# A change to a kernel

A Trainium2 kernel in raw Bass. Each change is traced through the code before it is run; then its result is given, and at the end why.

## The inputs

From the reference program:

~~~python
kernel_name = 'mk_prb_d1_jaxref_r2_3a6c15'
~~~

The reference program's inputs, by name, type and shape:

~~~text
L0_attn_x: float32 [4, 2048, 512]
L0_attn_Wqkv: float32 [512, 1536]
L0_attn_conv_w: float32 [512, 32, 4]
L0_attn_conv_b: float32 [512]
L0_attn_null_k: float32 [1, 1, 512]
L0_attn_null_v: float32 [1, 1, 512]
L0_attn_W_out: float32 [512, 512]
L0_attn_b_out: float32 [512]
L0_ffn_router_w: float32 [64, 512]
L0_ffn_e_bias: float32 [64]
L0_ffn_gate_w: float32 [64, 512, 256]
L0_ffn_up_w: float32 [64, 512, 256]
L0_ffn_down_w: float32 [64, 256, 512]
L0_ffn_sh_gate_w: float32 [512, 1024]
L0_ffn_sh_up_w: float32 [512, 1024]
L0_ffn_sh_down_w: float32 [1024, 512]
~~~

## The kernel

This version passes the check below. Parts that the changes do not touch are left out, as marked.

~~~python
from contextlib import ExitStack
import numpy as np
import concourse.bass as bass
from concourse import mybir
F32 = mybir.dt.float32
F32R = mybir.dt.float32r
BF16 = mybir.dt.bfloat16
I32 = mybir.dt.int32
ALU = mybir.AluOpType
ACT = mybir.ActivationFunctionType
AX = mybir.AxisListType.X
P = 128
BATCH, SEQ, DIM = 4, 2048, 512
TOK = BATCH * SEQ
HEADS, DH, CF = 16, 32, 4
NC = SEQ // CF
DC = DIM // P
HPC = P // DH
EXPERTS, TOPK, GROUPS, TOPG = 64, 8, 8, 4
# ... lines 20 to 24 left out
TB = 512
TPB = TB // P
NSTEP = TOK // TB
NTILE = TOK // P
CPB = TB // CF
RB = 256
RT = RB // P
# ... lines 32 to 35 left out
def hold(eng, sem, value, passed):
    eng.wait_ge(sem, value)
    eng.sem_inc(passed, 1)
class Steps:
    def __init__(self, eng, sem, base, passed=None):
        self.eng, self.sem, self.base, self.passed, self.n = eng, sem, base, passed, 0
# ... lines 42 to 47 left out
    def hold(self):
        hold(self.eng, self.sem, self.base + self.n, self.passed)
def opener(nc, ctx, tag=""):
    def sb(name, shape, dt=F32):
        return ctx.enter_context(nc.sbuf_tensor(tag + name, shape, dt))
# ... lines 53 to 67 left out
SLOTS = 12
HALF = HSH // 2
HJ = HALF // P
KM = 3 * DH + 2 * HPC
KN = KM + 2 * HPC
NG = NTILE // 4
GU_UNITS = 3
GOPS = 13
class Early:
    def __init__(self, nc, ctx):
        sb, _, sem = opener(nc, ctx, "ab_")
        self.q = sb("q", [KN, HPC, QC], F32R)
        self.kc = sb("kc", [KM, HPC, NC], F32R)
        self.vc = sb("vc", [P, NC // P, P])
# ... lines 82 to 84 left out
        self.head_rows = sb("head_rows", [KM, HPC])
        self.mask = sb("mask", [P, NC])
        self.ident = sb("ident", [P, P])
        self.raw = sb("raw", [P, 2 * DC * P])
        self.heads_in = sem("heads_in")
        self.loaded = sem("loaded")
    def load(self, sp, t, scratch):
        sp.dma_start(self.head_rows[3 * DH:KM, :], t["head_rows"]).then_inc(self.heads_in, 16)
        sp.dma_start(scratch[0:KN, 0, 0:P], t["null_heads"]).then_inc(self.heads_in, 16)
        sp.dma_start(self.mask[:, :], t["key_mask"]).then_inc(self.loaded, 16)
        sp.dma_start(self.nullv[:, :], t["null_v_col"]).then_inc(self.loaded, 16)
        for i, part in enumerate(("hi", "hi", "lo")):
            sp.dma_start(self.q[i * DH:(i + 1) * DH, :, :].bitcast(F32),
# ... lines 98 to 104 stand in the diff
                         src[:, 0:P].rearrange("(k p) n -> p k n", p=P)).then_inc(self.loaded, 16)
    def place_heads(self, dve, kc):
        return dve.tensor_copy(kc[3 * DH:KM, :, :], self.head_rows[3 * DH:KM, :, None].broadcast_to([2 * HPC, HPC, NC]))
    def prepare(self, dve, scratch):
# ... lines 109 to 118 stand in the diff
        sb, ps, sem = opener(nc, ctx)
        wraw = [sb(f"a_wraw{i}", [P, DC, DIM]) for i in range(2)]
# ... lines 121 to 129 stand in the diff
        trif = sb("a_trif", [P, P])
        tri = sb("a_tri", [P, P], BF16)
        ones = sb("a_ones", [P, P], BF16)
        before = sb("a_before", [P, GROUPS, GROUPS])
        mhalf = sb("a_mhalf", [P, TPB])
        x = sb("a_x", [P, TPB, DIM])
        xn = sb("a_xn", [P, TPB, DIM])
        xT = sb("a_xT", [P, DC, TB])
        xT_hi = sb("a_xT_hi", [P, DC, TB], F32R)
        xT_lo = sb("a_xT_lo", [P, DC, TB], F32R)
        qs = sb("a_qs", [P, DC, TB])
# ... lines 141 to 148 stand in the diff
        ve = sb("a_ve", [P, TPB])
        y0 = sb("a_y0", [P, TPB])
        ya = sb("a_ya", [P, TPB])
        yb = sb("a_yb", [P, TPB])
        rstd = sb("a_rstd", [P, TPB])
# ... lines 154 to 183 left out
        bank = [ps(f"a_bank{i}", [P, 512]) for i in range(8)]
# ... lines 185 to 188 left out
        late_w_in = sem("a_late_w_in")
# ... lines 190 to 192 left out
        passed = t["passed"]
# ... lines 194 to 210 left out
        kc_out = sem("a_kc_out")
        vc_out = sem("a_vc_out")
# ... lines 213 to 215 left out
        spare_zeroed = sem("a_spare_zeroed")
        spare_out = sem("a_spare_out")
        blank_ready = sem("a_blank_ready")
        cnt_out = sem("a_cnt_out")
        filled = {k: sem(f"a_filled_{k}") for k in A_PER}
# ... lines 221 to 227 stand in the diff
            def load_x(s):
                sp.dma_start(x[:, :, :], t["x"][bass.ds(s * TB, TB), :].rearrange("(i p) c -> p i c", p=P))\
                    .then_inc(x_in, 16)
            def load_wq(i):
# ... lines 232 to 239 stand in the diff
            sp.dma_start(wrt[:, :, 0:EXPERTS], t["router_t"].rearrange("(k p) n -> p k n", p=P)).then_inc(w_in, 16)
# ... lines 241 to 247 stand in the diff
                hold(sp, xn_ready, (s + 1) * TPB, passed)
                if not last:
                    load_x(s + 1)
                sp.dma_start(t["xn"][bass.ds(s * TB, TB), :].rearrange("(i p) c -> p i c", p=P), xn[:, :, :])\
                    .then_inc(xn_out, 16)
            def step(s, ahead, last):
                if not ahead:
                    sp.wait_ge(q_out, 32 * s)
                    sp.wait_ge(kc_out, 32 * s)
                    sp.wait_ge(vc_out, 16 * s)
                    sp.wait_ge(wq_lo_ready, 3)
                    early.load(sp, t, wraw[0])
                hold(sp, xT_lo_ready, (s + 1) * DC, passed)
                for dst, src in ((t["xT_hi"], xT_hi), (t["xT_lo"], xT_lo)):
                    sp.dma_start(dst[:, :, bass.ds(s * TB, TB)].rearrange("c p n -> p c n"), src[:, :, :].bitcast(F32))\
                        .then_inc(xT_out, 16)
                if ahead:
                    next_x(s + 1, last)
                hold(sp, q_split, s * 2 + 2, passed)
                for dst, src in ((t["q_lo"], qs[:, :, :]), (t["q_hi"], q_hi[:, :, :].bitcast(F32))):
# ... lines 268 to 274 stand in the diff
                hold(sp, emptied["pos"], nth("pos", s, 0), passed)
                sp.dma_start(t["pos"][:, bass.ds(s * TPB * EXPERTS, TPB * EXPERTS)],
                             posm[:, :, :].rearrange("p a e -> p (a e)")).then_inc(pos_out, 16)
                hold(sp, w8_ready, s + 1, passed)
                sp.dma_start(t["w8"][:, bass.ds(s * TPB * TOPK, TPB * TOPK)], w8[:, :, :].rearrange("p a k -> p (a k)"))\
                    .then_inc(w8_out, 16)
            sp.wait_ge(spare_zeroed, 1)
            for dst in (t["xn"], t["base0"]):
                sp.dma_start(dst[TOK:TOK + P, :], spare[:, :]).then_inc(spare_out, 16)
            def clear(s):
                sp.dma_start(t["base1"][bass.ds(s * TB, TB), :].rearrange("(i p) c -> p i c", p=P),
                             spare[:, None, :].broadcast_to([P, TPB, DIM])).then_inc(spare_out, 16)
            sp.dma_start(t["base1"][TOK:TOK + P, :], spare[:, :]).then_inc(spare_out, 16)
# ... lines 288 to 300 left out
            sp.wait_ge(early.loaded, 16 * 11)
        @block.gpsimd
        def _(pool):
            pool.memset(blank[:, :, 1], 0).then_inc(blank_ready, 1)
            pool.iota(blank[:, :, 0], pattern=[[0, NCOL]], base=TOK, channel_multiplier=1).then_inc(blank_ready, 1)
            pool.wait_ge(w_in, 16 * NLOADS)
            def inv_sqrt(s):
                pool.wait_ge(var_ready, s + 1)
                pool.tensor_tensor(y0[:, :], ve[:, :], mhalf[:, :], ALU.pow).then_inc(pow_ready, 1)
            def split(ready, count, x, hi, done, s):
                hold(pool, ready, count, passed)
                pool.tensor_copy(hi[:, :, :], x[:, :, :]).then_inc(done, 1)
                pool.wait_ge(done, s * 2 + 1)
                pool.tensor_tensor(x[:, :, :], x[:, :, :], hi[:, :, :].bitcast(F32), ALU.subtract).then_inc(done, 1)
# ... lines 315 to 323 left out
        def _(act):
            def turned(s):
                for k in range(DC):
                    act.wait_ge(filled["xT"], nth("xT", s, k))
                    act.copy(xT[:, k, :], bank[k][:, :]).then_inc(emptied["xT"], 1)
            def split_x(s, first):
                if not first:
                    act.wait_ge(filled["qkv"], nth("qkv", s - 1, 11))
                    act.wait_ge(xT_out, 32 * s)
                act.wait_ge(emptied["xT"], nth("xT", s, DC - 1))
                for k in range(DC):
                    act.copy(xT_hi[:, k, :], xT[:, k, :]).then_inc(xT_hi_ready, 1)
            def step(s, first, last):
                act.wait_ge(filled["router"], nth("router", s, 0))
# ... lines 338 to 341 left out
                tiles = slice(s * TPB, (s + 1) * TPB) if isinstance(s, int) else bass.ds(s * TPB, TPB)
                act.copy(early.s_null[:, tiles, :], routed[:, :, EXPERTS:ROUTED]).then_inc(emptied["router"], 1)
                for i in range(12):
                    if i == 8 and not last:
                        turned(s + 1)
                    act.wait_ge(filled["qkv"], nth("qkv", s, i))
                    src = bank[RING_BANK[("qkv", i)]]
                    if i == 0 and not first:
                        act.wait_ge(q_out, 32 * s)
                    if i < 4:
                        act.copy(qs[:, i, :], src[:, :]).then_inc(emptied["qkv"], 1)
                    else:
                        dst = ks if i < 8 else vs
                        act.copy(dst[:, i % 4, :, :], src[:, :].rearrange("p (j c) -> p c j", c=CF))\
                            .then_inc(emptied["qkv"], 1)
# ... lines 357 to 368 stand in the diff
            act.wait_ge(w_in, 16 * NLOADS)
            turned(0)
            split_x(0, True)
            act.wait_ge(wq_in[2], 16)
            act.copy(wq_hi[:, :, 2 * DIM:3 * DIM], wraw[0][:, :, :]).then_inc(wq_hi_ready, 1)
# ... lines 374 to 378 left out
        def _(dve):
# ... lines 380 to 383 left out
            def layernorm(s, st, first):
# ... lines 385 to 401 left out
                if not first:
                    dve.wait_ge(filled["xT"], 4 * s)
# ... lines 404 to 407 left out
            def split_x(s):
                for k in range(DC):
                    dve.wait_ge(xT_hi_ready, nth("xT", s, k))
# ... lines 411 to 476 left out
            def pick(s, st, first):
# ... lines 478 to 489 left out
                for k in range(0, TOPK, 2):
# ... lines 491 to 499 left out
                    st.hold()
                dve.sem_inc(w8_ready, 1)
            def step(s, first, last):
                st = Steps(dve, dve_done, s * STEP_MARKS + LN_MARKS + 3, passed)
                if not last:
                    layernorm(s + 1, st, False)
                route(s, st, first)
# ... lines 507 to 517 stand in the diff
                    ptmp[:, :, :], pb[:, 0:TPB * EXPERTS].rearrange("p (a e) -> p a e", a=TPB), 1.0,
                    carry[:, None, :].broadcast_to([P, TPB, EXPERTS]), ALU.add, ALU.add))
                st.wait()
                st.mark(dve.tensor_tensor(posm[:, :, :], ptmp[:, :, :], sel[:, :, :], ALU.mult))
                st.mark(dve.tensor_tensor(carry[:, :], carry[:, :], pb[:, TPB * EXPERTS:(TPB + 1) * EXPERTS], ALU.add))
                st.wait()
                dve.sem_inc(emptied["pos"], 1)
                if last:
# ... lines 526 to 530 left out
            dve.wait_ge(w_in, 16 * NLOADS)
            s0 = Steps(dve, dve_done, 0, passed)
# ... lines 533 to 544 left out
            dve.tensor_reduce(wrt[:, :, EXPERTS:ROUTED], null_terms.rearrange("p k (h d) -> p k h d", d=DH), AX, ALU.add)\
# ... lines 546 to 555 left out
        @block.tensor
        def _(pe):
            def bank_free(kind, i, s, first):
                g = RING.index((kind, i))
                if g >= 4:
# ... lines 561 to 567 stand in the diff
                for k in range(DC):
                    if not first:
# ... lines 570 to 575 stand in the diff
            def step(s, first, last):
                b = bank_free("router", 0, s, first)
                pe.wait_ge(emptied["xT"], nth("xT", s, DC - 1))
                if first:
                    pe.wait_ge(null_w_ready, 1)
                for i in range(TPB):
                    for k in range(DC):
                        last_i = pe.matmul(b[:, i * ROUTED:(i + 1) * ROUTED], xT[:, k, i * P:(i + 1) * P], wrt[:, k, :],
                                           start=k == 0, stop=k == DC - 1)
                last_i.then_inc(filled["router"], 1)
                for m in range(12):
                    b = bank_free("qkv", m, s, first)
# ... lines 588 to 591 left out
                    cols = slice(m * P, (m + 1) * P)
                    for k in range(DC):
                        for n, (wt, xt) in enumerate(((wq_hi, xT_hi), (wq_hi, xT_lo), (wq_lo, xT_hi))):
                            last_i = pe.matmul(b[:, :], wt[:, k, cols], xt[:, k, :], start=k == 0 and n == 0,
                                               stop=k == DC - 1 and n == 2)
# ... lines 597 to 618 stand in the diff
                    dst = b[:, i * EXPERTS:(i + 1) * EXPERTS]
                    for n in range(min(i + 1, TPB)):
# ... lines 621 to 626 stand in the diff
            step(0, True, False)
            with pe.Fori(1, NSTEP - 1) as s:
                step(s, False, False)
            step(NSTEP - 1, False, True)
def stage_b(nc, t, early):
    ctx = ExitStack()
    with ctx:
        sb, ps, sem = opener(nc, ctx, "b_")
        q = [early.q] + [sb(f"q{r}", [KN, HPC, QC], F32R) for r in range(1, 3)]
        kc = [early.kc, sb("kc1", [KM, HPC, NC], F32R)]
        vc = [early.vc, sb("vc1", [P, NC // P, P])]
        null_heads, nullv, mask, ident = early.null_heads, early.nullv, early.mask, early.ident
        ones = sb("ones", [P, DH])
        mx = sb("mx", [P, QTC, HPC])
        nm = sb("nm", [P, QTC, KN], F32R)
        d_null = sb("d_null", [P, QTC, HPC])
# ... lines 643 to 661 left out
        pos = [sb(f"pos{r}", [P, 4, EXPERTS]) for r in range(2)]
# ... lines 663 to 688 left out
        kv_in = [sem(f"kv_in{r}") for r in range(2)]
# ... lines 690 to 772 left out
        def _(sp):
            def load_q(u):
# ... lines 775 to 779 left out
                for i, part in enumerate(("q_hi", "q_hi", "q_lo")):
                    sp.dma_start(q[r][i * DH:(i + 1) * DH, :, :].bitcast(F32),
                                 t[part][c, :, lo_:lo_ + QC].rearrange("(h r) n -> r h n", r=DH)).then_inc(q_in[r], 16)
            def load_kv(g):
                r, b, c = g % 2, g // DC, g % DC
                if g >= 2:
                    sp.wait_ge(t_filled, t_null((g - 1) * NCH - 1) + 1)
# ... lines 787 to 794 stand in the diff
            def load_raw(i):
                r = raw[i % 2]
                hf, j = i // 6, i % 6
                if i >= 2:
                    sp.wait_ge(w_lo_ready, i - 1)
                if j < HJ:
                    cols = slice(hf * HALF + j * P, hf * HALF + (j + 1) * P)
                    for a, src in enumerate((t["sh_gate"], t["sh_up"])):
                        sp.dma_start(r[:, a * DC * P:(a + 1) * DC * P].rearrange("p (k n) -> p k n", k=DC),
                                     src[:, cols].rearrange("(k p) n -> p k n", p=P)).then_inc(raw_in[i % 2], 16)
# ... lines 805 to 808 left out
            def load_xT(s):
# ... lines 810 to 812 left out
                for dst, src in ((xT_hi, t["xT_hi"]), (xT_lo, t["xT_lo"])):
                    sp.dma_start(dst[:, :, :].bitcast(F32), src[:, :, cols].rearrange("c p n -> p c n")).then_inc(xT_in, 16)
            def load_x(s):
                rows = slice(s % NSTEP * TB, (s % NSTEP + 1) * TB)
# ... lines 817 to 820 left out
            def store_x(s):
                rows = slice(s % NSTEP * TB, (s % NSTEP + 1) * TB)
                sp.wait_ge(y_emptied, TPB * (s + 1))
                sp.dma_start(t["base0"][rows, :].rearrange("(i p) c -> p i c", p=P), x[:, :, :]).then_inc(base_out, 16)
# ... lines 825 to 830 left out
            def load_group(g):
# ... lines 832 to 835 left out
                sp.dma_start(pos[r][:, :, :].rearrange("p a e -> p (a e)"), t["pos"][:, cols]).then_inc(group_in[r], 16)
            sp.sem_inc(q_in[0], 48)
            sp.sem_inc(kv_in[0], 64)
# ... lines 839 to 885 left out
        def _(pool):
# ... lines 887 to 893 left out
            def mask_diagonal(u):
                for h in range(HPC):
                    pool.wait_ge(t_emptied, t_index(u, u % NCH, h) + 1)
                    pool.affine_select(p_diag[:, h, :], p_diag[:, h, :], [[1, QC]], ALU.is_ge, 0.0, base=1 - CF,
                                       channel_multiplier=-CF).then_inc(masked, 1)
# ... lines 899 to 904 left out
            for u in range(NU):
# ... lines 906 to 908 left out
                g, part = (u - 1) // GU_UNITS - 1, (u - 1) % GU_UNITS
# ... lines 910 to 916 left out
        def _(act):
            def split_w(i):
# ... lines 919 to 924 left out
                act.copy(chunk((wgu_hi, wd_hi), i), raw[i % 2][:, :]).then_inc(w_hi_ready, 1)
# ... lines 926 to 929 left out
            def exponent(u, kt, h):
                i, n = t_index(u, kt, h), u % NCH
                act.wait_ge(t_filled, i + 1)
                if kt == n:
                    dst = p_diag
# ... lines 935 to 940 left out
                else:
                    c = past_index(u, kt)
                    dst = p_past[c % 2]
# ... lines 944 to 946 left out
                act.activation(dst[:, h, :], ps_t[i % 2][:, :], ACT.Exp, scale=SCALE).then_inc(t_emptied, 1)
# ... lines 948 to 960 left out
            def split_h(s, j):
# ... lines 962 to 964 left out
                act.copy(hT_hi[:, j, :], hT[:, :]).then_inc(h_hi_ready, 1)
# ... lines 966 to 998 left out
        def _(dve):
# ... lines 1000 to 1048 left out
            def invert(u, i):
                dve.wait_ge(den_ready, u + 1)
                part = den[:, i * P:(i + 1) * P]
# ... lines 1052 to 1072 left out
            def group(g, e):
                r = g % 2
                done = g * GOPS + e
# ... lines 1076 to 1142 left out
            for u in range(NU):
                s, gate = steps(u)
                for k in range(SLOTS):
# ... lines 1146 to 1189 left out
                    g, part = (u - 1) // GU_UNITS, (u - 1) % GU_UNITS
                    at = part * SLOTS + k
# ... lines 1192 to 1198 left out
        def _(pe):
# ... lines 1200 to 1210 left out
            def turn_max(u):
                pe.wait_ge(nm_ready, u + 1)
                pe.wait_ge(s_emptied, 16 * u + 15)
                for qt in range(QTC):
                    last = pe.transpose(s_bank(u, 16)[0:KN, qt * P:(qt + 1) * P], nm[:, qt, :].bitcast(F32), ident[:, :])
# ... lines 1216 to 1230 left out
            def values(u, kt):
                g, n = u // NCH, u % NCH
                if kt == n:
                    pe.wait_ge(masked, HPC * (u + 1))
                    src = p_diag
                    if u:
                        pe.wait_ge(od_emptied, u)
                else:
                    pe.wait_ge(t_emptied, t_index(u, kt, HPC - 1) + 1)
                    src = p_past[past_index(u, kt) % 2]
                first, stop = kt == n, kt == n - 1 or n == 0
                for h in range(HPC):
                    head = slice(h * DH, (h + 1) * DH)
                    last = pe.matmul(ps_o[head, :], vc[g % 2][:, kt, head], src[:, h, :], start=first, stop=stop)
                last.then_inc(pv_done, 1)
            def denominators(u):
# ... lines 1247 to 1253 left out
                src = p_sum if n else p_diag
                for h in range(HPC):
                    last = pe.matmul(ps_d[h * DH:(h + 1) * DH, :], ones[:, :], src[:, h, :], start=True, stop=True)
                last.then_inc(d_filled, 1)
            def gate_up(s, j, a, part):
                dst = ps_f[a]
# ... lines 1260 to 1273 left out
                for k in (2 * part, 2 * part + 1):
                    for n, (wt, xt) in enumerate(((wgu_hi, xT_hi), (wgu_hi, xT_lo), (wgu_lo, xT_hi))):
                        last = pe.matmul(dst[:, :], wt[:, j, a, k, :], xt[:, k, :], start=k == 0 and n == 0,
# ... lines 1277 to 1331 left out
        sb, _, sem = opener(nc, ctx, "ec_")
# ... lines 1333 to 1348 left out
        for dst, src in ((self.wout, t["wout_t"]), (self.dft, t["dft_d"])):
# ... lines 1350 to 1354 left out
        first, back = self.s[:, 0:quarter], self.s[:, quarter + 1:half + 1][:, ::-1]
# ... lines 1356 to 1370 left out
        for m, dst in enumerate(banks):
# ... lines 1372 to 1376 left out
        for m, src in enumerate(banks):
            act.wait_ge(self.w2_filled, m + 1)
            act.copy(self.w2[:, m, :], src[:, :]).then_inc(self.w2_ready, 1)
def stage_e(nc, t, ahead):
    ctx = ExitStack()
    with ctx:
        sb, ps, sem = opener(nc, ctx, "e_")
        HC = HID // P
        GU = 2 * DC * HID
        ident = sb("ident", [P, P])
# ... lines 1387 to 1405 left out
        rows = [sb(f"rows{s}", [P, RT, DIM]) for s in range(2)]
# ... lines 1407 to 1410 left out
        passed = t["passed"]
# ... lines 1412 to 1648 left out
        def _(pe):
            pe.sem_inc(y_filled, 4)
            pe.wait_ge(used_in, 32)
            def transposes(b, s, turn, first=False):
                hold(pe, gathered[s], (turn + 1) * 16 * RT, passed)
                for k in range(DC):
                    if k % 2 == 0 and not first:
                        pe.wait_ge(xT_lo_ready, b * 2 - 1 + k // 2)
                    for i in range(RT):
                        o = k % 2 * RB + i * P
                        last = pe.transpose(ps_t[k // 2][:, o:o + P], xg[s][:, i, k * P:(k + 1) * P], ident[:, :])
                    if k % 2:
                        last.then_inc(t_filled, 1)
            def gate_up(b, s):
                pe.wait_ge(gu_lo_ready, b + 1)
                pe.wait_ge(xT_lo_ready, b * 2 + 2)
                for kind, (dst, free, filled) in enumerate(((ps_g, g_emptied, g_filled), (ps_u, h_ready, u_filled))):
                    pe.wait_ge(free, b + 1)
                    for h in range(HC):
                        for k in range(DC):
                            w0, x0 = (kind * DC + k) * HID + h * P, k * RB
                            for n, (w, x) in enumerate(((wgu_hi, xT_hi), (wgu_hi, xT_lo), (wgu_lo, xT_hi))):
                                last = pe.matmul(dst[s][:, h * RB:(h + 1) * RB], w[s][:, w0:w0 + P], x[s][:, x0:x0 + RB],
                                                 start=k == 0 and n == 0, stop=k == DC - 1 and n == 2)
                    last.then_inc(filled, 1)
            def down(b, s):
                pe.wait_ge(d_lo_ready, b + 1)
                pe.wait_ge(h_lo_ready, b + 1)
                for i in range(RT):
                    pe.wait_ge(y_emptied, b * 2 + i + 1)
                    for h in range(HC):
                        h0 = h * RB + i * P
                        for n, (x, w) in enumerate(((hT_hi, wd_hi), (hT_hi, wd_lo), (hT_lo, wd_hi))):
                            last = pe.matmul(ps_y[i][:, :], x[s][:, h0:h0 + P], w[s][:, h * DIM:(h + 1) * DIM],
# ... lines 1683 to 1704 left out
def stage_c(nc, t, ahead):
    ctx = ExitStack()
    with ctx:
        sb, ps, sem = opener(nc, ctx, "c_")
        HALF_T = SEQ // 2
        Q4 = SEQ // 4
        HT = Q4 // P
        NCOS, NSIN = DIM // 2 + 1, DIM // 2 - 1
        MB = SEQ // 4 // P
        RING = 6
# ... lines 1715 to 1731 left out
        last = fold[0][0:1, :, :, :].rearrange("p a k n -> p (a k) n")
        bank = [ps(f"bank{i}", [P, 512]) for i in range(8)]
# ... lines 1734 to 1767 left out
        def unit(n):
            m, v, b = n // U, n // BATCH % 2, n % BATCH
            k1 = [b * SEQ + (m * P + p) * 2 + v for p in (0, P - 1)]
            rows = P - 1 if (m, v) == (0, 0) else P
# ... lines 1772 to 1780 left out
        def _(sp):
# ... lines 1782 to 1786 left out
            def load_rows(n):
                e = n % RING
                rows, a, b = unit(n)
# ... lines 1790 to 1792 left out
                else:
                    sp.wait_ge(out_done[e], stored(e, n // RING))
                for i, src in enumerate((t["base0"], t["base1"])):
                    o = i * 2 * DIM
                    sp.dma_start(cell[e][:, o:o + DIM], src[a, :]).then_inc(rows_in[e], 16)
                    sp.dma_start(cell[e][:, o + DIM:o + 2 * DIM], src[b, :]).then_inc(rows_in[e], 16)
# ... lines 1799 to 1819 left out
            for b in range(BATCH):
                row = b * SEQ + MID_ROW
                for i, src in enumerate((t["base0"], t["base1"])):
                    sp.dma_start(last[0:1, i * BATCH + b, :], src[row:row + 1, :]).then_inc(last_in, 16)
            for n in range(NU_):
                rows, a, b = unit(n)
# ... lines 1826 to 1831 left out
                else:
# ... lines 1833 to 1836 left out
                    sp.dma_start(t["out"][hi, :], down(n)[most:rows, :]).then_inc(out_done[e], 16)
# ... lines 1838 to 1840 left out
            for b in range(BATCH):
                row = b * SEQ + MID_ROW
                sp.dma_start(t["out"][row:row + 1, :], last[0:1, b, :]).then_inc(last_done, 16)
            for e in range(RING):
                sp.wait_ge(out_done[e], stored(e, len(range(e, NU_, RING))))
            sp.wait_ge(last_done, 16 * BATCH)
        @block.gpsimd
        def _(pool):
            for n in range(NU_):
                e = n % RING
                pool.wait_ge(rows_in[e], 64 * (n // RING + 1))
# ... lines 1852 to 1858 left out
        def _(pe):
            def bias_row():
                pe.wait_ge(const_in, 16 * 5)
                for k in range(DC):
                    last_i = pe.matmul(bank[4][DH:DH + 1, 0:NCOS], bcol[:, k:k + 1], dft[:, k, 0:NCOS], start=k == 0,
                                       stop=k == DC - 1)
                last_i.then_inc(bias_filled, 1)
            def project(b, v):
                for i in range(HT):
                    n = (b * 2 + v) * HT + i
                    dst = bank[n % 4]
                    if n >= 4:
                        pe.wait_ge(y_emptied, n - 3)
                    for part, c0, c1 in ((0, 0, NCOS), (1, NCOS, DIM)):
                        if i == 0:
                            pe.wait_ge(fold_ready[v], (b * DC + DC - 1) * 2 + part + 1)
                        for k in range(DC):
                            last_i = pe.matmul(dst[:, c0:c1], fold[v][:, part, k, i * P:(i + 1) * P], w2[:, k, c0:c1],
                                               start=k == 0, stop=k == DC - 1)
                    last_i.then_inc(y_filled, 1)
# ... lines 1879 to 1885 left out
            for k in range(DC):
                last_i = pe.matmul(bank[4][0:BATCH, 0:NCOS], mid[:, k, :], w2[:, k, 0:NCOS], start=k == 0, stop=k == DC - 1)
            last_i.then_inc(mid_filled, 1)
            def turn_rows(n):
# ... lines 1890 to 1892 left out
                pe.matmul(bank[n % 2][:, :], flip[:, :], turned[n % 2][:, :], start=True, stop=True).then_inc(r_filled, 1)
            pe.wait_ge(y_emptied, 2 * BATCH * HT)
            for n in range(NU_):
                m, v, b = n // U, n // BATCH % 2, n % BATCH
                dst = bank[4 + n % 4]
# ... lines 1898 to 1903 left out
                for a, c0, c1 in ((0, 0, NCOS), (1, NCOS, DIM)):
                    for k in range(HT):
                        last_i = pe.matmul(dst[:, c0:c1], tab[m][:, 2 * v + a, k, :], y[v][:, b * HT + k, c0:c1], start=k == 0,
                                           stop=k == HT - 1 and bool(a or v))
                    if not a and not v:
                        last_i = pe.matmul(dst[:, c0:c1], alt[:, b if m else BATCH + b, :], y_mid[:, :], start=False, stop=True)
                last_i.then_inc(pq_filled, 1)
# ... lines 1911 to 1913 left out
            for b in range(BATCH):
                pe.wait_ge(p_emptied, NU_)
                dst = bank[4 + b]
                for k in range(HT):
                    pe.matmul(dst[0:1, 0:NCOS], alt_p[:, :], y[0][:, b * HT + k, 0:NCOS], start=k == 0, stop=False)
                last_i = pe.matmul(dst[0:1, 0:NCOS], alt_last[:, b:b + 1], y_mid[:, :], start=False, stop=True)
            last_i.then_inc(last_filled, 1)
        @block.scalar
        def _(act):
            for n in range(2 * BATCH * HT):
# ... lines 1924 to 1930 left out
                act.copy(y[v][:, b * HT + i, :], bank[n % 4][:, :]).then_inc(y_emptied, 1)
            act.wait_ge(mid_filled, 1)
            act.copy(y_mid[0:BATCH, :], bank[4][0:BATCH, 0:NCOS]).then_inc(mid_emptied, 1)
            for n in range(NU_):
# ... lines 1935 to 1937 left out
                act.copy(qs[n % 2][:, 1:1 + NSIN], bank[4 + n % 4][:, NCOS:DIM]).then_inc(q_emptied, 1)
        @block.vector
        def _(dve):
            dve.memset(y_mid[:, :], 0.0)
            dve.memset(d[:, HALF_T:], 0.0)
            for r in range(2):
                last_i = dve.memset(qs[r][:, :], 0.0)
            last_i.then_inc(zeroed, 1)
            def sums(b):
                for k in range(DC):
# ... lines 1948 to 1950 left out
                    dve.wait_ge(att_in[i % RING], 16 * (i // RING + 1))
# ... lines 1952 to 1986 left out
            def rows_down(n):
                dve.wait_ge(r_filled, n + 1)
                dve.tensor_tensor(down(n), down(n), bank[n % 2][:, :], ALU.add).then_inc(out_ready, 1)
# ... lines 1990 to 1996 left out
            for b in range(BATCH):
                src = bank[4 + b]
                dve.tensor_tensor(last[:, b, 0:NCOS], last[:, b, 0:NCOS], src[0:1, 0:NCOS], ALU.add)
                last_i = dve.tensor_tensor(last[:, b, NCOS:DIM], last[:, b, NCOS:DIM], src[0:1, 1:1 + NSIN][:, ::-1], ALU.add)
            last_i.then_inc(last_ready, 1)
def internal(nc):
    def d(name, shape, dt=F32):
# ... lines 2004 to 2010 stand in the diff
def layout(L0_attn_x, L0_attn_Wqkv, L0_attn_conv_w, L0_attn_conv_b, L0_attn_null_k, L0_attn_null_v, L0_attn_W_out,
           L0_attn_b_out, L0_ffn_router_w, L0_ffn_e_bias, L0_ffn_gate_w, L0_ffn_up_w, L0_ffn_down_w, L0_ffn_sh_gate_w,
           L0_ffn_sh_up_w, L0_ffn_sh_down_w):
    def a(v):
        return np.ascontiguousarray(np.asarray(v, dtype=np.float32))
# ... lines 2016 to 2029 stand in the diff
        alt[b, :, b] = np.where(np.arange(P) % 2, -1.0, 1.0)
        alt_last[b, b] = 1
    alt[DH, 1, :, 0] = 1
    tt = np.arange(SEQ // 4 + 1, dtype=np.float64)[:, None]
    k1 = np.arange(SEQ // 2, dtype=np.float64)[None, :]
    ang = 2 * np.pi * ((tt * k1) % SEQ) / SEQ
    cos_t, sin_t = np.cos(ang), np.sin(ang)
    sin_t[-1] /= 2
    n4 = SEQ // 4
    trig = np.stack([cos_t[:n4, 0::2], sin_t[:n4, 0::2], cos_t[:n4, 1::2], sin_t[1:, 1::2]])
    trig = trig.reshape(4, n4 // P, P, n4 // P, P).transpose(3, 2, 0, 1, 4)
    late = np.where(np.arange(P)[:, None] >= CF * np.arange(P // CF)[None, :] + CF - 1, 0.0, -BIG)
    ee = np.arange(DIM, dtype=np.float64)[:, None]
# ... lines 2043 to 2050 stand in the diff
        b_out_col=np.ascontiguousarray(a(L0_attn_b_out).reshape(DC, P).T),
        router_t=np.ascontiguousarray(a(L0_ffn_router_w).T), e_bias_row=rows(L0_ffn_e_bias), e_number_row=rows(np.arange(1, EXPERTS + 1)),
        gate_w=a(L0_ffn_gate_w), up_w=a(L0_ffn_up_w), down_w=a(L0_ffn_down_w),
        sh_gate=a(L0_ffn_sh_gate_w), sh_up=a(L0_ffn_sh_up_w), sh_down=a(L0_ffn_sh_down_w),
        ident=np.eye(P, dtype=np.float32), tri=np.triu(np.ones((P, P), np.float32), 1), ones=np.ones((P, P), np.float32),
        before=np.ascontiguousarray(np.broadcast_to(np.tril(np.ones((GROUPS, GROUPS), np.float32), -1), (P, GROUPS, GROUPS))),
        bidx=np.arange(3 * P, dtype=np.float32).reshape(P, 3),
        mhalf=np.full((P, TPB), -0.5, np.float32),
        trig=np.ascontiguousarray(trig).astype(np.float32), alt=alt.reshape(DH + 1, 2 * BATCH, P), alt_last=alt_last,
        alt_p=np.where(np.arange(P) % 2, -1.0, 1.0).astype(np.float32)[:, None],
        flip=np.ascontiguousarray(np.eye(P, dtype=np.float32)[::-1]), dft_d=dft_d)
# ... lines 2062 to 2082 left out
~~~

## The check

Each version is built for the chip and then run in the instruction-level simulator with its race detector on. The run must end, and the outputs must be finite and agree with the reference within bounds. A version can fail by a data race, a semaphore race, a deadlock, NaN or inf, wrong values, a read of memory that it has not written, or a refusal by the build. The simulator fills memory that was never written with NaN and refuses most reads of bytes that still belong to an earlier tile.

## Change 1, to the kernel above

~~~diff
--- before.py
+++ after.py
@@ -98,7 +98,7 @@
                          t["q_" + part][0, :, 0:QC].rearrange("(h r) n -> r h n", r=DH)).then_inc(self.loaded, 16)
         for i, part in enumerate(("hi", "lo", "hi")):
             sp.dma_start(self.kc[i * DH:(i + 1) * DH, :, :].bitcast(F32),
-                         t["kc_" + part][0, :, 0:NC].rearrange("(h r) n -> r h n", r=DH)).then_inc(self.loaded, 16)
+                         t["kc_" + part][0:DH, :, 0:NC]).then_inc(self.loaded, 16)
         sp.dma_start(self.vc[:, :, :], t["vc"][0:NC, 0:P].rearrange("(n p) d -> p n d", p=P)).then_inc(self.loaded, 16)
         for a, src in enumerate((t["sh_gate"], t["sh_up"])):
             sp.dma_start(self.raw[:, a * DC * P:(a + 1) * DC * P].rearrange("p (k n) -> p k n", k=DC),
@@ -109,10 +109,11 @@
         dve.wait_ge(self.heads_in, 32)
         self.place_heads(dve, self.kc)
         dve.tensor_copy(self.null_heads[:, :], scratch[0:KN, 0, 0:P])
-RING = ([("router", 0)] + [("qkv", i) for i in range(12)] + [("kc", 0), ("vc", 0), ("pos", 0)])
+RING = ([("router", 0)] + [("qkv", i) for i in range(12)] + [("pos", 0), ("vc", 0)])
 RING_BANK = {g: 4 + i % 4 for i, g in enumerate(RING)}
+RING_LAST = {b: g for g, b in RING_BANK.items()}
 ROUTED = EXPERTS + HEADS
-A_PER = {"xT": 4, "router": 1, "qkv": 12, "kc": 1, "vc": 1, "pos": 1}
+A_PER = {"xT": 4, "router": 1, "qkv": 12, "kc": 1, "vt": 1, "vc": 1, "pos": 1}
 def stage_a(nc, t, early):
     ctx = ExitStack()
     with ctx:
@@ -121,9 +122,8 @@
         wq_hi = sb("a_wq_hi", [P, DC, 3 * DIM], F32R)
         wq_lo = sb("a_wq_lo", [P, DC, 3 * DIM], F32R)
         wrt = sb("a_wrt", [P, DC, ROUTED])
-        wconv = sb("a_wconv", [P, DC, CF, P])
-        kbias = sb("a_kbias", [P, DC])
-        vbias = sb("a_vbias", [P, DIM])
+        wconv = sb("a_wconv", [P, DC, CF, DH])
+        bias = sb("a_bias", [P, HPC])
         ebias = sb("a_ebias", [P, EXPERTS])
         number = sb("a_number", [P, EXPERTS])
         ident = early.ident
@@ -141,8 +141,9 @@
         q_hi = sb("a_q_hi", [P, DC, TB], F32R)
         ks = sb("a_ks", [P, DC, CF, CPB])
         vs = sb("a_vs", [P, DC, CF, CPB])
-        kcs = sb("a_kcs", [P, DC, CPB])
-        kc_hi = sb("a_kc_hi", [P, DC, CPB], F32R)
+        kcs = sb("a_kcs", [P, HPC, CPB])
+        kc_hi = sb("a_kc_hi", [P, HPC, CPB], F32R)
+        vT = sb("a_vT", [P, HPC, CPB])
         vcs = sb("a_vcs", [P, DIM])
         stats = sb("a_stats", [P, TPB, 6])
         mv = sb("a_mv", [P, TPB, 2])
@@ -221,7 +222,7 @@
         emptied = {k: sem(f"a_emptied_{k}") for k in A_PER}
         def nth(kind, step, i):
             return step * A_PER[kind] + i + 1
-        NLOADS = 10
+        NLOADS = 9
         block = ctx.enter_context(nc.Block())
         @block.sync
         def _(sp):
@@ -232,8 +233,8 @@
                 sp.dma_start(wraw[i % 2][:, :, :],
                              t["wqkv"][:, i * DIM:(i + 1) * DIM].rearrange("(k p) n -> p k n", p=P)).then_inc(wq_in[i], 16)
             load_x(0)
-            for dst, src in ((ident, t["ident"]), (trif, t["tri"]), (mhalf, t["mhalf"]), (kbias, t["conv_b_col"]),
-                             (vbias, t["conv_b_row"]), (ebias, t["e_bias_row"]), (number, t["e_number_row"])):
+            for dst, src in ((ident, t["ident"]), (trif, t["tri"]), (mhalf, t["mhalf"]), (bias, t["conv_b_col"]),
+                             (ebias, t["e_bias_row"]), (number, t["e_number_row"])):
                 sp.dma_start(dst[:, :], src).then_inc(w_in, 16)
             sp.dma_start(before[:, :, :], t["before"]).then_inc(w_in, 16)
             sp.dma_start(sel[:, :, :].rearrange("p a e -> p (a e)")[:, 0:P], t["ones"]).then_inc(w_in, 16)
@@ -241,7 +242,7 @@
             load_wq(0)
             sp.dma_start(null_row, t["null_k_row"]).then_inc(null_in, 16)
             load_wq(1)
-            sp.dma_start(wconv[:, :, :, :], t["conv_bd"]).then_inc(late_w_in, 16)
+            sp.dma_start(wconv[:, :, :, :], t["conv_w"]).then_inc(late_w_in, 16)
             sp.wait_ge(wq_lo_ready, 1)
             load_wq(2)
             def next_x(s, last):
@@ -268,7 +269,7 @@
                     sp.dma_start(dst[:, :, bass.ds(s * TB, TB)].rearrange("c p n -> p c n"), src).then_inc(q_out, 16)
                 hold(sp, kc_split, s * 2 + 2, passed)
                 for dst, src in ((t["kc_lo"], kcs[:, :, :]), (t["kc_hi"], kc_hi[:, :, :].bitcast(F32))):
-                    sp.dma_start(dst[:, :, bass.ds(s * CPB, CPB)].rearrange("c p n -> p c n"), src).then_inc(kc_out, 16)
+                    sp.dma_start(dst[:, :, bass.ds(s * CPB, CPB)], src).then_inc(kc_out, 16)
                 clear(s)
                 hold(sp, emptied["vc"], nth("vc", s, 0), passed)
                 sp.dma_start(t["vc"][bass.ds(s * CPB, CPB), :], vcs[:, :]).then_inc(vc_out, 16)
@@ -357,12 +358,23 @@
                 if not last:
                     split_x(s + 1, False)
                 act.wait_ge(filled["kc"], nth("kc", s, 0))
+                act.wait_ge(filled["vt"], nth("vt", s, 0))
                 if not first:
                     act.wait_ge(kc_out, 32 * s)
-                for k in range(DC):
-                    last_i = act.activation(kcs[:, k, :], bank[RING_BANK[("kc", 0)]][:, k * CPB:(k + 1) * CPB], ACT.Identity,
-                                            bias=kbias[:, k:k + 1])
+                for h in range(HPC):
+                    last_i = act.activation(kcs[:, h, :], bank[h][:, 0:CPB], ACT.Identity, bias=bias[:, h:h + 1])
                 last_i.then_inc(emptied["kc"], 1)
+                if not first:
+                    act.wait_ge(filled["vc"], nth("vc", s - 1, 0))
+                for h in range(HPC):
+                    last_i = act.activation(vT[:, h, :], bank[h][:, CPB:2 * CPB], ACT.Identity, bias=bias[:, h:h + 1])
+                last_i.then_inc(emptied["vt"], 1)
+                act.wait_ge(filled["vc"], nth("vc", s, 0))
+                if not first:
+                    act.wait_ge(vc_out, 16 * s)
+                act.copy(vcs[:, :].rearrange("p (k h o) -> p h k o", k=DC, h=HPC),
+                         bank[RING_BANK[("vc", 0)]][:, :].rearrange("p (h k o) -> p h k o", h=HPC, k=DC))\
+                    .then_inc(emptied["vc"], 1)
             for i in range(2):
                 act.wait_ge(wq_in[i], 16)
                 act.copy(wq_hi[:, :, i * DIM:(i + 1) * DIM], wraw[i][:, :, :]).then_inc(wq_hi_ready, 1)
@@ -507,11 +519,6 @@
                 pick(s, st, first)
                 if not last:
                     split_x(s + 1)
-                dve.wait_ge(filled["vc"], nth("vc", s, 0))
-                if not first:
-                    dve.wait_ge(vc_out, 16 * s)
-                dve.tensor_tensor(vcs[:, :], bank[RING_BANK[("vc", 0)]][:, :], vbias[:, :], ALU.add)\
-                    .then_inc(emptied["vc"], 1)
                 dve.wait_ge(filled["pos"], nth("pos", s, 0))
                 pb = bank[RING_BANK[("pos", 0)]]
                 st.mark(dve.scalar_tensor_tensor(
@@ -561,7 +568,7 @@
                     k, o = RING[g - 4]
                     pe.wait_ge(emptied[k], nth(k, s, o))
                 elif not first:
-                    k, o = RING[g + len(RING) - 4]
+                    k, o = RING_LAST[RING_BANK[(kind, i)]]
                     pe.wait_ge(emptied[k], nth(k, s - 1, o))
                 return bank[RING_BANK[(kind, i)]]
             def transposes(s, first):
@@ -570,6 +577,9 @@
                         pe.wait_ge(emptied["xT"], nth("xT", s - 1, k))
                     if k == 0:
                         pe.wait_ge(xn_ready, TPB * (s + 1))
+                        if not isinstance(s, int) or s > 1:
+                            pe.wait_ge(emptied["kc"], nth("kc", s - 2, 0))
+                            pe.wait_ge(emptied["vt"], nth("vt", s - 2, 0))
                     for i in range(TPB):
                         last_i = pe.transpose(bank[k][:, i * P:(i + 1) * P], xn[:, i, k * P:(k + 1) * P], ident[:, :])
                     last_i.then_inc(filled["xT"], 1)
@@ -597,22 +607,18 @@
                     last_i.then_inc(filled["qkv"], 1)
                     if m == 7 and not last:
                         transposes(s + 1, False)
-                b = bank_free("kc", 0, s, first)
-                pe.wait_ge(emptied["qkv"], nth("qkv", s, 7))
+                pe.wait_ge(emptied["xT"], nth("xT", s if last else s + 1, DC - 1))
                 if first:
                     pe.wait_ge(late_w_in, 16)
-                for k in range(DC):
+                for kind, src, done, at in (("kc", ks, 7, 0), ("vt", vs, 11, CPB)):
+                    hold(pe, emptied["qkv"], nth("qkv", s, done), passed)
                     for c in range(CF):
-                        last_i = pe.matmul(b[:, k * CPB:(k + 1) * CPB], wconv[:, k, c, :], ks[:, k, c, :], start=c == 0,
-                                           stop=c == CF - 1)
-                last_i.then_inc(filled["kc"], 1)
-                b = bank_free("vc", 0, s, first)
-                pe.wait_ge(emptied["qkv"], nth("qkv", s, 11))
-                for k in range(DC):
-                    for c in range(CF):
-                        last_i = pe.matmul(b[:, k * P:(k + 1) * P], vs[:, k, c, :], wconv[:, k, c, :], start=c == 0,
-                                           stop=c == CF - 1)
-                last_i.then_inc(filled["vc"], 1)
+                        for k in range(DC):
+                            for h in range(HPC):
+                                head = slice(h * DH, (h + 1) * DH)
+                                last_i = pe.matmul(bank[h][k * DH:(k + 1) * DH, at:at + CPB], wconv[head, k, c, :],
+                                                   src[head, k, c, :], start=c == 0, stop=c == CF - 1)
+                    last_i.then_inc(filled[kind], 1)
                 b = bank_free("pos", 0, s, first)
                 pe.wait_ge(route_ready, s + 1)
                 for i in range(TPB + 1):
@@ -621,6 +627,11 @@
                         last_i = pe.matmul(dst, (tri if n == i else ones)[:, :], selb[:, n, :], start=n == 0,
                                            stop=n == min(i + 1, TPB) - 1)
                 last_i.then_inc(filled["pos"], 1)
+                b = bank_free("vc", 0, s, first)
+                pe.wait_ge(emptied["vt"], nth("vt", s, 0))
+                for h in range(HPC):
+                    last_i = pe.transpose(b[:, h * P:(h + 1) * P], vT[:, h, :], ident[:, :])
+                last_i.then_inc(filled["vc"], 1)
             pe.wait_ge(w_in, 16 * NLOADS)
             pe.wait_ge(const_ready, 1)
             transposes(0, True)
@@ -787,8 +798,7 @@
                     sp.wait_ge(pv_done, pv_first((g - 1) * NCH))
                 for i, part in enumerate(("kc_hi", "kc_lo", "kc_hi")):
                     sp.dma_start(kc[r][i * DH:(i + 1) * DH, :, :].bitcast(F32),
-                                 t[part][c, :, b * NC:(b + 1) * NC].rearrange("(h r) n -> r h n", r=DH))\
-                        .then_inc(kv_in[r], 16)
+                                 t[part][c * DH:(c + 1) * DH, :, b * NC:(b + 1) * NC]).then_inc(kv_in[r], 16)
                 sp.dma_start(vc[r][:, :, :],
                              t["vc"][b * NC:(b + 1) * NC, c * P:(c + 1) * P].rearrange("(n p) d -> p n d", p=P))\
                     .then_inc(kv_in[r], 16)
@@ -2004,7 +2014,7 @@
         return nc.dram_tensor(f"mid_{name}", shape, dt, kind="Internal").ap()
     return dict(
         xn=d("xn", (TOK + P, DIM)), q_hi=d("q_hi", (DC, P, TOK)), q_lo=d("q_lo", (DC, P, TOK)),
-        kc_hi=d("kc_hi", (DC, P, TOK // CF)), kc_lo=d("kc_lo", (DC, P, TOK // CF)), vc=d("vc", (TOK // CF, DIM)),
+        kc_hi=d("kc_hi", (P, HPC, TOK // CF)), kc_lo=d("kc_lo", (P, HPC, TOK // CF)), vc=d("vc", (TOK // CF, DIM)),
         xT_hi=d("xT_hi", (DC, P, TOK)), xT_lo=d("xT_lo", (DC, P, TOK)), base0=d("base0", (TOK + P, DIM)), base1=d("base1", (TOK + P, DIM)), w8=d("w8", (P, NTILE * TOPK)), pos=d("pos", (P, NTILE * EXPERTS)),
         cnt=d("cnt", (P, EXPERTS)), ids=d("ids", (NSLOT, 2), I32), blk=d("blk", (1, 3 * P), I32), used=d("used", (1, 3), I32),
         attT=d("attT", (DC, P, TOK)), passed=nc.alloc_semaphore("passed"))
@@ -2016,14 +2026,11 @@
     def rows(v):
         return np.ascontiguousarray(np.broadcast_to(a(v).reshape(1, -1), (P, a(v).size)))
     conv = a(L0_attn_conv_w).reshape(DC, HPC, DH, DH, CF)
-    conv_bd = np.zeros((P, DC, CF, P), np.float32)
     head_rows = np.zeros((2, HPC, HPC), np.float32)
     null_heads = np.zeros((2, HPC, HPC, DH), np.float32)
     alt = np.zeros((DH + 1, 2, BATCH, P), np.float32)
     alt_last = np.zeros((DH + 1, BATCH), np.float32)
     for h in range(HPC):
-        s = slice(h * DH, (h + 1) * DH)
-        conv_bd[s, :, :, s] = conv[:, h].transpose(2, 0, 3, 1)
         head_rows[:, h, h] = 1
         null_heads[:, h, h] = 1
     for b in range(BATCH):
@@ -2043,8 +2050,9 @@
     angd = 2 * np.pi * ((ee * np.arange(DIM // 2 + 1)[None, :]) % DIM) / DIM
     dft_d = np.concatenate([np.cos(angd), np.sin(angd[:, 1:DIM // 2])], axis=1).astype(np.float32)
     return dict(
-        x=a(L0_attn_x).reshape(TOK, DIM), wqkv=a(L0_attn_Wqkv), conv_bd=conv_bd,
-        conv_b_col=np.ascontiguousarray(a(L0_attn_conv_b).reshape(DC, P).T), conv_b_row=rows(L0_attn_conv_b),
+        x=a(L0_attn_x).reshape(TOK, DIM), wqkv=a(L0_attn_Wqkv),
+        conv_w=np.ascontiguousarray(conv.transpose(1, 3, 0, 4, 2).reshape(P, DC, CF, DH)),
+        conv_b_col=np.ascontiguousarray(a(L0_attn_conv_b).reshape(DC, HPC, DH).transpose(0, 2, 1).reshape(P, HPC)),
         null_k_row=rows(L0_attn_null_k), head_rows=head_rows.reshape(2 * HPC, HPC),
         null_heads=np.concatenate([np.zeros((KM, P), np.float32), null_heads.reshape(2 * HPC, P)]), key_mask=np.concatenate([np.zeros((P, NC - P // CF)), late], 1).astype(np.float32),
         null_v_col=np.ascontiguousarray(a(L0_attn_null_v).reshape(DC, P).T), wout_t=np.ascontiguousarray(a(L0_attn_W_out).T),
~~~

### Trace

1. Hunks in order.
- `early.load`: reads `t["kc_*"][0:DH, :, 0:NC]`.
- `RING` drops `kc` and ends `pos`, `vc`; `RING_LAST` and the kind `vt` are added.
- `wconv` becomes `[P, DC, CF, DH]`; `bias [P, HPC]` replaces `kbias`, `vbias`.
- `kcs`, `kc_hi` become `[P, HPC, CPB]`; `vT` is new.
- `NLOADS` 10 to 9; `vbias` load removed; `conv_w` loaded.
- `kc` store without rearrange.
- ScalarE empties `bank[h][:, 0:CPB]` into `kcs`, `bank[h][:, CPB:2*CPB]` into `vT`, and the `vc` bank into `vcs`.
- VectorE loses the `vcs` add and its two waits.
- `bank_free` uses `RING_LAST`; `transposes` waits on `emptied["kc"]`, `emptied["vt"]`.
- PE: 32x32 tiled conv matmuls into banks 0 to 3; `pos`; then `vT` transposed into the `vc` bank.
- `load_kv`, `internal`, `layout`: new shapes.

2. Loads. Six in the loop, `before`, `ones`, `wrt`: 9 increments of `w_in`, equal to `NLOADS`.

3. Ring. 15 entries, bank `4 + i % 4`: router 4; qkv0..11 take 5,6,7,4 three times; pos (13) takes 5; vc (14) takes 6. `RING_LAST`: bank 4 qkv11, 5 pos, 6 vc, 7 qkv10. In step s, router waits for qkv11 of s-1, qkv0 for pos, qkv1 for vc, qkv2 for qkv10. `pos` waits on `RING[9]` = qkv8 (bank 5), `vc` on `RING[10]` = qkv9 (bank 6). Each bank's previous user is covered.

4. Can ScalarE still read banks 0 to 3 when PE overwrites them? `transposes(s + 1)` waits on `nth("kc", s - 1, 0)` and `nth("vt", s - 1, 0)`, the last conv before it. `transposes(0)` and `transposes(1)` are ints not above 1 and no conv precedes them. Middle trip s=3: `transposes(4)` waits for value 3, the emptying of step 2. Last: `transposes(7)` in loop trip 6 waits for 6. The conv of step s waits on `nth("xT", s + 1, 3)`, so `turned(s + 1)` has finished; in step 7 it waits for 32. In step 7 no transposes run, so what orders its conv after the reads of step 6's `kc`/`vt`? `hold(pe, emptied["qkv"], nth("qkv", 7, 7))` is met by a ScalarE copy queued after those activations, and PE's `vc` transposes of step 6 already waited on `emptied["vt"]` = 7, raised on the last `vT` activation, behind the `kcs` ones. Closed.

5. Bank collision between `kc` reads and `vt` writes in one bank? ScalarE waits on both `filled["kc"]` and `filled["vt"]` before the first read, so no matmul is in flight there. Between matmuls: the Trainium skill, "PSUM — Partial Sum Buffer", says different row tiles must not write one bank together while column tiles may. Row tile h writes only `bank[h]`; k selects the quadrant. The xT transposes before them are separated by the `emptied["xT"]` wait.

6. Accumulation. `bank[h]`, quadrant k: `start=c == 0` clears only that bank and quadrant. The four k groups are interleaved but lie in different quadrants, which that page calls independent. The `vt` start clears the bits of the finished `kc` columns, not their data. Operands `wconv[head]` and `src[head]` share start partition 0/32/64/96; outputs start at k*32. The Trainium skill, "TensorE: Matmul & The Clock Gate", allows these tile positions, and stage B already writes `ps_o[head, :]` up to partition 96.

7. Layout. `conv` is (k, h, out, in, c); `transpose(1, 3, 0, 4, 2)` gives (h, in, k, c, out), so `wconv[head, k, c, :]` is [in, out] and the product is [out, j] on partitions k*32+o of `bank[h]`. `conv_b_col` is ((k, o), h), matching `bias[:, h]`. DRAM `kc` is ((k, o), h, j); `load_kv` takes rows `c*DH..`, giving [r, h, n] as before. `vT[:, h, :]` is [128, 128] since CPB = 128; transposed, the bank holds [j, (h, k, o)], copied to `vcs` (k, h, o) through matching `p h k o` views. The bias formerly in `vbias` is now added before the transpose; values agree.

8. `kcs` reuse waits on `kc_out` 32*s as before; `vT` rewrite waits on `filled["vc"]` of s-1; `vcs` rewrite on `vc_out` 16*s. `vT` is written before PE's wait on `emptied["vt"]`. `late_w_in` still guards `wconv`; `w_in` guards `bias`.

9. Deadlock? In step s ScalarE runs `split_x(s + 1)` (needs qkv11 of s and `xT_out` 32*(s+1)), then waits for `kc`, `vt`, `vc`. PE's `vc` follows `pos`, which needs `route_ready` s+1; VectorE's `route(s)` follows `layernorm(s + 1)`, which needs `filled["xT"]` 4*(s+1), from `transposes(s)`, issued in step s-1. `route` needs the activation of the router bank that raises `sc_ready` at the start of ScalarE's step. VectorE's `split_x(s + 1)` needs `xT_hi_ready`, raised before the new waits. SP waits for `emptied["vc"]`, then `pos`; `xT_out` 32*(s+1) comes from SP's step s before these. No cycle; the split schedule on GpSimd (lines 315 to 323) is left out.

10. Semaphore order. The removed VectorE wait on `filled["vc"]` protected only `vcs`. In the old code PE wrote `pos` after `vc`; now `pos` of step s can complete earlier. Does `posm` or `ptmp` lose ordering? VectorE's write of `posm` in step s against SP's store of step s-1: the removed `dve.wait_ge(vc_out, 16 * s)` covered the `vc` store, issued before the `pos` store, so it never covered `posm`; `pos_out` waits are not printed.

11. `hold` is a wait followed by an increment of `passed`. `vc_out`: SP issues the store of step s only after `emptied["vc"]` s+1, which follows ScalarE's `vc_out` 16*s wait on the same queue, so no later increment meets it. `filled["vt"]` s+2 needs ScalarE's qkv copies of step s+1, after its wait. `emptied["vt"]` s+1 (step s) is waited by PE at value s in `transposes(s + 1)`; the increment needs `filled["vt"]`, issued after that wait. `emptied["xT"]` next rises only after a later `transposes`. `emptied["vc"]` s+2 against SP's hold for s+1: ScalarE's `vc_out` wait orders it. The new `hold` on `emptied["qkv"]` value qkv7 can be passed by later increments from the same in-order engine, which imply it. `act.wait_ge(filled["vc"], s)` precedes `emptied["vt"]`, which gates the next increment.

12. Space shrinks: `wconv` loses 6 KiB, `vbias` 2 KiB, `vT` adds 2 KiB.

13. Weighing. No fault follows from the printed lines. The riskiest new access is the conv write into banks 0 to 3, shared with xT; it is closed by `pe.wait_ge(emptied["xT"], nth("xT", s if last else s + 1, DC - 1))` and the two new waits in `transposes`. Residual risks: a refusal of the row tile at partition 96, and step 7's reuse of those banks, closed through the `emptied["vt"]` wait. The forecast is a pass.

Verdict before the run: it passes the check (chance of passing: 70 in 100).

### Result

The version passed the check. It also gave the right result on a Trainium2 chip.

## Why change 1 passed

A near version failed with a data race:

~~~text
PsumBankConflict: PSUM bank conflict (core 0): Activation READ(a_bank0) and the earlier PE WRITE(a_bank0) both use PSUM bank 0, partitions 0-31, and nothing orders them: the earlier instruction is PE instruction #257 and engine Activation is only synchronized with PE instructions through #256.
Prior Instruction I-1395 :  PE Matmult wait:S[a_emptied_qkv]>=12 out=[dt.float32@a_bank0_set+128:[[512, 32], [1, 128]]] in=[dt.float32@a_vs_set:[[2048, 32], [1, 128]], dt.float32@a_wconv_set:[[512, 32], [1, 32]]] start_tensor_calc=True stop_tensor_calc=False tile_size=(32, 32) tile_position=(0, 0) 
[cut]
~~~

From that version to this one:

~~~diff
--- before.py
+++ after.py
@@ -359,4 +359,5 @@
                     split_x(s + 1, False)
                 act.wait_ge(filled["kc"], nth("kc", s, 0))
+                act.wait_ge(filled["vt"], nth("vt", s, 0))
                 if not first:
                     act.wait_ge(kc_out, 32 * s)
@@ -364,5 +365,4 @@
                     last_i = act.activation(kcs[:, h, :], bank[h][:, 0:CPB], ACT.Identity, bias=bias[:, h:h + 1])
                 last_i.then_inc(emptied["kc"], 1)
-                act.wait_ge(filled["vt"], nth("vt", s, 0))
                 if not first:
                     act.wait_ge(filled["vc"], nth("vc", s - 1, 0))
@@ -612,5 +612,5 @@
                     pe.wait_ge(late_w_in, 16)
                 for kind, src, done, at in (("kc", ks, 7, 0), ("vt", vs, 11, CPB)):
-                    pe.wait_ge(emptied["qkv"], nth("qkv", s, done))
+                    hold(pe, emptied["qkv"], nth("qkv", s, done), passed)
                     for c in range(CF):
                         for k in range(DC):
~~~

The change packs two results into each of banks 0 to 3: the `kc` matmuls write `bank[h]` columns `0:CPB`, the `vt` matmuls columns `CPB:2 * CPB`, on the same quadrants. The deciding rule comes from the Trainium skill, "PSUM — Partial Sum Buffer": two engines on one bank and quadrant at once collide even at disjoint columns, so the guard goes by bank, not by address.

The line that keeps it is `act.wait_ge(filled["vt"], nth("vt", s, 0))`, placed before the first `kcs` activation. PE writes banks 0 to 3 again only in `transposes`, behind the `emptied["kc"]` and `emptied["vt"]` waits, or in the last step's conv, behind kernel step 14's wait on `emptied["vt"]`.

In the near version that wait stood after the `kcs` activations, so ScalarE read `bank[0]` knowing only `filled["kc"]`. The message names the write: I-1395, PE instruction #257, the first `vt` matmul (`a_emptied_qkv` >= 12 is `nth("qkv", 0, 11)`, output `a_bank0_set+128`, input `a_vs_set`, partitions 0-31), while ScalarE is synchronized only through #256, the last `kc` matmul by count of the printed matmuls and transposes (16 in `transposes(0)`, 16 router, 144 qkv, 16 in `transposes(1)`, 64 `kc`), which raises `filled["kc"]`. The reading instruction is cut; it is likely the `kcs[:, 0, :]` activation. By that page such an overlap gives `PSUM_COLLISION` and wrong reads on trn2; no chip run of the near version is shown (not run). The other difference, `hold` in place of `pe.wait_ge` on `emptied["qkv"]`, adds an increment of `passed` and does not order ScalarE's read after the `vt` matmuls.

The trace in hindsight. The forecast was right. Step 5 decided it: ScalarE waits on both `filled["kc"]` and `filled["vt"]` before its first read of the shared banks, the very wait the near version had too late. Steps 4 and 13 are false in their numbers: `NSTEP` is 8192 / 512 = 16, so the last step is 15, not 7. `transposes(15)` in loop trip 14 waits for 14, the last conv waits for `emptied["xT"]` 64, and the `vc` transposes of step 14 wait for `emptied["vt"]` 15. Step 7 is an ordinary loop trip that does run `transposes(8)`. The ordering argument holds with these numbers. Step 6's citation of `ps_o[head, :]` shows only output columns at partition 96; the build and the chip run settle the doubt of step 13 about the row tile at 96. Steps 8 to 10 rested partly on left-out lines: the GpSimd split schedule, the line that raises `route_ready`, and the `pos_out` waits. The run, with its race detector on, found no deadlock or race there.

To carry over. When a change places two matmul results in disjoint columns of one PSUM bank and quadrant, and PE does not wait for the first result to be emptied before it issues the second group, check that the engine that empties the first result waits for the completion of the second group too, before its first read of that bank.
